# A change to a kernel

A Trainium2 kernel in raw Bass. Each change is traced through the code before it is run; then its result is given, and at the end why.

## The inputs

From the reference program:

~~~python
kernel_name = 'mk_vit_tower_d2_tok_img768_r4_90a1f1'
~~~

The reference program's inputs, by name, type and shape:

~~~text
x: float32 [64, 3, 96, 96]
L0_tok_W: float32 [192, 768]
L0_tok_b: float32 [192]
L0_tok_class_embed: float32 [1, 1, 192]
L0_tok_position_embed: float32 [1, 37, 192]
L0_attn_W_in: float32 [192, 768]
L0_attn_conv_w: float32 [384, 1, 4]
L0_attn_conv_b: float32 [384]
L0_attn_W_x: float32 [384, 44]
L0_attn_W_dt: float32 [12, 384]
L0_attn_b_dt: float32 [384]
L0_attn_A_log: float32 [384, 16]
L0_attn_Dp: float32 [384]
L0_attn_W_out: float32 [384, 192]
L0_ffn_router_w: float32 [8, 192]
L0_ffn_Wg: float32 [8, 768, 192]
L0_ffn_Wu: float32 [8, 768, 192]
L0_ffn_Wd: float32 [8, 192, 768]
L1_attn_fwd_W_in: float32 [768, 192]
L1_attn_fwd_conv_w: float32 [384, 4]
L1_attn_fwd_conv_b: float32 [384]
L1_attn_fwd_W_x: float32 [80, 384]
L1_attn_fwd_W_dt: float32 [384, 48]
L1_attn_fwd_b_dt: float32 [384]
L1_attn_fwd_A_log: float32 [384, 16]
L1_attn_fwd_D: float32 [384]
L1_attn_fwd_W_out: float32 [192, 384]
L1_attn_bwd_W_in: float32 [768, 192]
L1_attn_bwd_conv_w: float32 [384, 4]
L1_attn_bwd_conv_b: float32 [384]
L1_attn_bwd_W_x: float32 [80, 384]
L1_attn_bwd_W_dt: float32 [384, 48]
L1_attn_bwd_b_dt: float32 [384]
L1_attn_bwd_A_log: float32 [384, 16]
L1_attn_bwd_D: float32 [384]
L1_attn_bwd_W_out: float32 [192, 384]
L1_ffn_weights_in: float32 [21, 192]
L1_ffn_weights_out: float32 [21, 192]
~~~

## The kernel

This version passes the check below. Parts that the changes do not touch are left out, as marked.

~~~python
from contextlib import ExitStack
import numpy as np
import concourse.bass as bass
from concourse import mybir
F32 = mybir.dt.float32
BF16 = mybir.dt.bfloat16
ALU = mybir.AluOpType
ACT = mybir.ActivationFunctionType
AX_X = mybir.AxisListType.X
IMAGES, SIDE, PATCH, COLORS = 64, 96, 16, 3
GRID = SIDE // PATCH
PATCHES = GRID * GRID
SEQ = PATCHES + 1
TOKENS = IMAGES * SEQ
D = 192
DP = D // 2
DH = 2
# ... lines 18 to 20 left out
J = INNER // 128
STATES = 16
TAPS = 4
BC = 2 * STATES
# ... lines 25 to 27 left out
NODES = 21
# ... lines 29 to 33 left out
CHUNKS = IMAGES // CI
CT = CI * SEQ
CPATCH = CI * PATCHES
# ... lines 37 to 44 stand in the diff
V_COLS = V_ALOG + J * STATES
def imgs(ap):
    return ap.rearrange("p (i t) -> p i t", t=SEQ)
class MambaWeights:
    def __init__(self, sb, name, rank, ratio, rev):
        self.name, self.rank, self.ratio, self.rev = name, rank, ratio, rev
        self.w_in = sb(f"{name}_w_in", [DP, DH, 2 * INNER], F32)
        self.w_x = sb(f"{name}_w_x", [128, J, rank + 3 * BC], F32)
        self.w_dt = sb(f"{name}_w_dt", [rank, INNER], F32)
        self.w_out = sb(f"{name}_w_out", [128, J, D], F32)
# ... lines 55 to 61 stand in the diff
    def col(self, at, j):
        return self.vec[:, at + j:at + j + 1]
    def load(self, sp, drams, done):
        for tile, dram in zip((self.w_in, self.w_x, self.w_dt, self.w_out, self.vec), drams):
            full = (slice(None),) * len(tile.shape)
            sp.dma_start(tile[full], dram).then_inc(done, 16)
def build(nc, t):
    with ExitStack() as whole:
        def keep(name, shape, dt):
            return whole.enter_context(nc.sbuf_tensor(name, shape, dt))
        h_all = keep("h_all", [DP, DH, TOKENS], F32)
        node_all = keep("node_all", [TP, GROUPS, NODES], F32)
        ident = keep("ident", [128, 128], F32)
        rep32 = keep("rep32", [3 * BC, BC], F32)
        sel = keep("sel", [3 * BC, BC, 128], BF16)
        mean_w = keep("mean_w", [DP, DP], F32)
        eps_ln = keep("eps_ln", [128, 1], F32)
        eps_scan = keep("eps_scan", [128, 1], F32)
        one = keep("one", [128, 1], F32)
        with (
            nc.sbuf_tensor("route_all", [TP, GROUPS, EXPERTS], F32) as route_all,
        ):
            mamba_phase(nc, t, first=True, h_all=h_all, z_all=None, logits_all=route_all, ident=ident, rep32=rep32,
                        sel=sel, mean_w=mean_w, eps_ln=eps_ln, eps_scan=eps_scan, one=one)
            expert_phase(nc, t, h_all, route_all, ident, sel)
        mamba_phase(nc, t, first=False, h_all=h_all, z_all=None, logits_all=node_all, ident=ident, rep32=rep32,
                    sel=sel, mean_w=mean_w, eps_ln=eps_ln, eps_scan=eps_scan, one=one)
        tree_phase(nc, t, h_all, node_all, ident)
def since(eng, sem, n):
    if not isinstance(n, int) or n > 0:
        eng.wait_ge(sem, n)
def mamba_phase(nc, t, first, h_all, z_all, logits_all, ident, rep32, sel, mean_w, eps_ln, eps_scan, one):
    tag = "a" if first else "c"
    LOGITS = EXPERTS if first else NODES
    with ExitStack() as ctx:
        def sb(name, shape, dt):
            return ctx.enter_context(nc.sbuf_tensor(f"{tag}_{name}", shape, dt))
        def pb(name, shape, dt):
            return ctx.enter_context(nc.psum_tensor(f"{tag}_{name}", shape, dt))
        def sem(name):
            return ctx.enter_context(nc.semaphore(f"{tag}_{name}"))
        if first:
            blocks = [MambaWeights(sb, "m0", 12, True, False)]
            loads = [t["m0"]]
        else:
            blocks = [MambaWeights(sb, "mf", 48, False, False), MambaWeights(sb, "mb", 48, False, True)]
            loads = [t["mf"], t["mb"]]
        NB = len(blocks)
        UNITS = NB * CHUNKS
        w_logit = sb("w_logit", [DP, DH, LOGITS], F32)
        hc = sb("hc", [DP, DH, CT], F32)
        rank_max = max(b.rank for b in blocks)
# ... lines 114 to 130 stand in the diff
            pos = sb("pos", [DP, DH, SEQ], F32)
            clsb = sb("clsb", [DP, DH, 2], F32)
            posb = sb("posb", [DP, DH, SEQ], F32)
# ... lines 134 to 142 stand in the diff
                self.cent = sb(f"{name}_cent", [DP, DH, CT], F32)
                self.sq = sb(f"{name}_sq", [DP, DH, CT], F32)
                self.rstd = sb(f"{name}_rstd", [DP, CT], F32)
                self.z = sb(f"{name}_z", [DP, DH, CT], F32)
                self.s_mean = sem(f"{name}_s_mean")
                self.s_cent = sem(f"{name}_s_cent")
                self.s_sq = sem(f"{name}_s_sq")
                self.s_var = sem(f"{name}_s_var")
                self.s_rstd = sem(f"{name}_s_rstd")
                self.s_z = sem(f"{name}_s_z")
        before, behind = Norm("before"), Norm("behind")
        s_load = sem("s_load")
        s_set = sem("s_set")
        s_alog = sem("s_alog")
        s_seta = sem("s_seta")
        s_zero = sem("s_zero")
        s_x = sem("s_x")
        s_tok = sem("s_tok")
        s_tokh = sem("s_tokh")
        s_hc = sem("s_hc")
        s_logit = sem("s_logit")
        s_chunk = sem("s_chunk")
        s_zst = sem("s_zst")
# ... lines 166 to 170 left out
        s_xc = sem("s_xc")
# ... lines 172 to 175 left out
        s_abs = sem("s_abs")
        s_exp = sem("s_exp")
        s_low = sem("s_low")
        s_delta = sem("s_delta")
# ... lines 180 to 182 left out
        s_v = sem("s_v")
        s_dec = sem("s_dec")
        s_ve = sem("s_ve")
        s_inv = sem("s_inv")
# ... lines 187 to 200 stand in the diff
                self.u = u
                self.buf = 0 if even else 1
                self.b = blocks[0] if first or even else blocks[1]
                self.c = u if first else half
                self.opens = first or even
                self.ends = first or not even
                self.g = u * NG
# ... lines 208 to 228 left out
        def _(sp):
# ... lines 230 to 239 left out
            if first:
                def load(c):
                    sp.wait_ge(s_tok, c)
                    sp.dma_start(xin[:, :, :], t["x"][c]).then_inc(s_x, 16)
                def store(c):
                    sp.wait_ge(behind.s_z, c + 1)
                    sp.dma_start(t["z_scratch"][:, :, bass.ds(c * CT, CT)], behind.z[:, :, :]).then_inc(s_zst, 16)
# ... lines 247 to 252 left out
                sp.wait_ge(s_zst, 16 * CHUNKS)
        @block.gpsimd
        def _(pool):
            g = nc.gpsimd
# ... lines 257 to 287 stand in the diff
                    used, count = ROWS[idx - 2]
                    pe.wait_ge(used, x.u * STATES + count)
                else:
                    since(pe, s_hcm, x.u * STATES - 1 + idx)
                if idx == 0:
                    pe.wait_ge(s_parts, x.u * 5 + 5)
                mm(ps_bc[:, idx % 2, 0:CT], sel[:, n, :], parts[x.buf][:, :], start=True, stop=True).then_inc(s_bc, 1)
# ... lines 295 to 301 stand in the diff
                s = gi * NS + n
                if s == 0:
# ... lines 304 to 335 stand in the diff
                        at = half * INNER + j * 128
                        m = mm(ps[:, j, 0:CT], x.b.w_in[:, k, at:at + 128], before.z[:, k, :],
                               start=(k == 0), stop=(k == DH - 1))
# ... lines 339 to 346 stand in the diff
                pe.wait_ge(s_xpad, x.u + 1)
                project_in(x, 1, s_gp)
            def f_dbl(x):
                pe.wait_ge(s_gate, x.u + 1)
                pe.wait_ge(s_xc, x.u * J + J)
                r = x.b.rank
                for j in range(J):
                    mm(ps[0:r, 0, 0:CT], x.b.w_x[:, j, 0:r], xc[x.buf][:, j, :], start=(j == 0), stop=(j == J - 1))
                for j in range(J):
                    m = mm(ps[0:3 * BC, 1, 0:CT], x.b.w_x[:, j, r:r + 3 * BC], xc[x.buf][:, j, :],
                           start=(j == 0), stop=(j == J - 1))
                m.then_inc(s_dbl, 1)
            def f_dt(x):
                pe.wait_ge(s_dblc, x.u * 3 + 2)
                for j in range(J):
                    m = mm(ps[:, j, 0:CT], x.b.w_dt[:, j * 128:(j + 1) * 128], dtr[0:x.b.rank, :], start=True, stop=True)
# ... lines 363 to 436 stand in the diff
        @block.scalar
        def _(act):
            a = nc.scalar.activation
            act.wait_ge(s_load, 16 * N_LOAD)
            act.wait_ge(s_alog, NB)
            use_set = nc.scalar.preload_act_table_set
            use_set("natural_log_exp_and_others")
            for b in blocks:
# ... lines 445 to 475 stand in the diff
                act.wait_ge(s_dbl, x.u + 1)
                a(dtr[0:r, :], ps[0:r, 0, 0:CT], ACT.Copy).then_inc(s_dblc, 1)
                a(bc[:, :], ps[0:3 * BC, 1, 0:CT], ACT.Copy).then_inc(s_dblc, 1)
                act.wait_ge(s_dblc, x.u * 3 + 2)
                a(parts[x.buf][:, :], bc[:, :], ACT.Copy).then_inc(s_dblc, 1)
            def f_soft(x):
# ... lines 482 to 489 stand in the diff
                act.wait_ge(s_exp, x.u * 2 + 1)
                a(lnx[:, :, :], absx[:, :, :], ACT.Ln, bias=one[:, :]).then_inc(s_exp, 1)
                use_set("natural_log_exp_and_others")
            def decay(x, gi):
                b = x.b
                if gi == 0 and b is blocks[0]:
                    act.wait_ge(s_seta, NB * 2)
                if b.ratio:
                    act.wait_ge(s_suf, x.u + 1)
                    src, lo, hi, take = suffix, 0, SEQ - 1, slice(1, SEQ)
                else:
                    act.wait_ge(s_delta, x.u * 2 + 2)
# ... lines 502 to 512 stand in the diff
                        a(imgs(e[:, n, j, :])[:, :, lo:hi], imgs(src[:, j, :])[:, :, take], ACT.Exp,
                          scale=b.a[:, at:at + 1]).then_inc(s_dec, 1)
# ... lines 515 to 550 stand in the diff
            units(act, Run())
        @block.vector
        def _(dve):
            v_ = nc.vector
            dve.wait_ge(s_load, 16 * N_LOAD)
            if first:
                v_.memset(mean_w[:, :], 1.0 / D).then_inc(s_set, 1)
                v_.memset(eps_ln[:, :], EPS_LN).then_inc(s_set, 1)
                v_.memset(eps_scan[:, :], EPS_SCAN).then_inc(s_set, 1)
                v_.memset(one[:, :], 1.0).then_inc(s_set, 1)
                v_.tensor_copy(sel[:, :, :], rep32[:, :].unsqueeze(2).broadcast_to([3 * BC, BC, 128])).then_inc(s_set, 1)
                for m in range(DH):
# ... lines 563 to 569 stand in the diff
                dve.wait_ge(s_seta, NB)
# ... lines 571 to 579 stand in the diff
                v_.tensor_tensor(n.z[:, :, :], n.cent[:, :, :], n.rstd[:, :].unsqueeze(1).broadcast_to([DP, DH, CT]),
                                 ALU.mult).then_inc(n.s_z, 1)
            def here(x):
                return h_all[:, :, bass.ds(x.c * CT, CT)]
            def f_tok(x):
                if not first:
                    return
                dve.wait_ge(s_tok, x.c + 1)
                for m in range(DH):
                    tokens = h_all[:, m, bass.ds(x.c * CT, CT)].rearrange("p (i t) -> p i t", t=SEQ)
                    v_.tensor_tensor(tokens[:, :, 1:SEQ],
                                     ps[0:DP, m, 0:CPATCH].rearrange("p (i t) -> p i t", t=PATCHES),
                                     posb[:, m:m + 1, 1:SEQ].broadcast_to([DP, CI, PATCHES]), ALU.add).then_inc(s_tokh, 1)
                tokens = here(x).rearrange("p m (i t) -> p m i t", t=SEQ)
                v_.tensor_copy(tokens[:, :, :, 0:1],
                               posb[:, :, 0:1].unsqueeze(2).broadcast_to([DP, DH, CI, 1])).then_inc(s_tokh, 1)
            def f_cent(x):
# ... lines 597 to 603 stand in the diff
            def f_conv(x):
                b = x.b
                dve.wait_ge(s_xpad, x.u + 1)
                for k in range(TAPS):
# ... lines 608 to 614 stand in the diff
                            dve.wait_ge(s_conv, x.u * TAPS * J + (k - 1) * J + j + 1)
                            v_.scalar_tensor_tensor(o, src, b.conv_w(j, k), o, ALU.mult, ALU.add).then_inc(s_conv, 1)
            def f_parts(x):
                p = parts[x.buf]
# ... lines 619 to 626 left out
                dve.wait_ge(s_parts, x.u * 5 + 4)
# ... lines 628 to 635 stand in the diff
                v_.tensor_tensor(delta[:, :, :], absx[:, :, :], delta[:, :, :], ALU.subtract).then_inc(s_low, 1)
                dve.wait_ge(s_low, x.u * 2 + 2)
                dve.wait_ge(s_exp, x.u * 2 + 2)
                v_.scalar_tensor_tensor(delta[:, :, :], lnx[:, :, :], 0.0, delta[:, :, :], ALU.max,
# ... lines 640 to 646 stand in the diff
                        return ap[:, ::-1]
                    v_.tensor_tensor_scan(back(suffix[:, :, :].rearrange("p j t -> p (j t)")),
                                          back(keep_bwd[:, :, :].rearrange("p i t -> p (i t)")),
                                          back(delta[:, :, :].rearrange("p j t -> p (j t)")), 0.0,
                                          ALU.mult, ALU.add).then_inc(s_suf, 1)
                v_.tensor_tensor(dx[:, :, :], delta[:, :, :], xc[x.buf][:, :, :], ALU.mult).then_inc(s_dx, 1)
            def flat(x, ap):
                f = ap[:, :, :, :].rearrange("p n j t -> p (n j t)")
                return f[:, ::-1] if x.b.rev else f
            def row(idx):
                return ps_bc[:, idx % 2:idx % 2 + 1, 0:CT].broadcast_to([128, J, CT])
# ... lines 658 to 670 stand in the diff
                    keep_ = keep_fwd[:, :, :].rearrange("p i t -> p (i t)")
# ... lines 672 to 684 stand in the diff
                    dve.wait_ge(s_bc, x.u * (2 * STATES) + idx + 1)
# ... lines 686 to 703 stand in the diff
                        v_.tensor_tensor(hc[:, :, :], hc[:, :, :], before.z[:, :, :], ALU.add).then_inc(s_hc, 1)
                else:
                    dve.wait_ge(s_hc, base + 2)
                    v_.tensor_tensor(hc[:, :, :], hc[:, :, :], res, ALU.add).then_inc(s_hc, 1)
# ... lines 708 to 756 stand in the diff
            units(dve, Run())
def expert_phase(nc, t, h_all, route_all, ident, sel):
    with ExitStack() as ctx:
        def sb(name, shape, dt):
            return ctx.enter_context(nc.sbuf_tensor(f"b_{name}", shape, dt))
        def pb(name, shape, dt):
            return ctx.enter_context(nc.psum_tensor(f"b_{name}", shape, dt))
        def sem(name):
            return ctx.enter_context(nc.semaphore(f"b_{name}"))
        z_all = sb("z_all", [DP, DH, TOKENS], F32)
# ... lines 767 to 771 left out
        first = sb("first", [TP, GROUPS], F32)
# ... lines 773 to 790 left out
        ps_t = pb("ps_t", [128, 2 * BANK], BF16)
# ... lines 792 to 823 left out
        def _(pool):
# ... lines 825 to 829 left out
            with pool.Fori(0, EXPERTS) as e:
                with pool.Fori(0, CHUNKS // 2) as cp:
                    for i in range(2):
                        s = e * CHUNKS + cp * 2 + i
                        pool.wait_ge(s_sc, s + 1 + 1)
                        here = bass.ds((cp * 2 + i) * CT, CT)
# ... lines 836 to 839 left out
        def _(dve):
# ... lines 841 to 844 left out
            steps = [0]
            def step(ins):
                steps[0] += 1
                ins.then_inc(s_r, 1)
                dve.wait_ge(s_r, steps[0])
# ... lines 850 to 873 left out
            src = weight
            for i in range(3):
                step(v_.tensor_copy(wparts[:, :, i * BC:i * BC + EXPERTS], src[:, :, :]))
                if i < 2:
                    step(v_.tensor_tensor(left[:, :, :], src[:, :, :], wparts[:, :, i * BC:i * BC + EXPERTS],
                                          ALU.subtract))
                    src = left
# ... lines 881 to 916 left out
        def _(pe):
            mm = nc.tensor.matmul
# ... lines 919 to 928 left out
            with pe.Fori(0, PAIRS) as pair:
                for wi in range(2):
                    with pe.Fori(0, CHUNKS // 2) as cp:
                        for i in range(2):
                            c = cp * 2 + i
                            s = (pair * 2 + wi) * CHUNKS + c
                            here = bass.ds(c * CT, CT)
# ... lines 936 to 957 left out
def tree_phase(nc, t, h_all, node_all, ident):
    with ExitStack() as ctx:
        def sb(name, shape, dt):
            return ctx.enter_context(nc.sbuf_tensor(f"d_{name}", shape, dt))
        def pb(name, shape, dt):
            return ctx.enter_context(nc.psum_tensor(f"d_{name}", shape, dt))
        def sem(name):
            return ctx.enter_context(nc.semaphore(f"d_{name}"))
# ... lines 966 to 977 left out
        ps_t = [pb(f"ps_t{i}", [128, BANK], F32) for i in range(2)]
# ... lines 979 to 1004 left out
        def _(dve):
            v_ = nc.vector
            steps = [0]
            def step(ins):
                steps[0] += 1
                ins.then_inc(s_s, 1)
                dve.wait_ge(s_s, steps[0])
# ... lines 1012 to 1018 left out
            for lo, n in ((0, 1), (1, 2), (3, 4), (7, 3)):
                left, right = children(reach, lo, n)
                here = slice(lo, lo + n)
# ... lines 1022 to 1104 left out
        "rep32": np.tile(np.eye(BC, dtype=np.float32), (3, 1)),
# ... lines 1106 to 1127 left out
~~~

## The check

Each version is built for the chip and then run in the instruction-level simulator with its race detector on. The run must end, and the outputs must be finite and agree with the reference within bounds. A version can fail by a data race, a semaphore race, a deadlock, NaN or inf, wrong values, a read of memory that it has not written, or a refusal by the build. The simulator fills memory that was never written with NaN and refuses most reads of bytes that still belong to an earlier tile.

## Change 1, to the kernel above

~~~diff
--- before.py
+++ after.py
@@ -37,8 +37,9 @@
 TG = 4
 TP = CT // TG
 GROUPS = CHUNKS * TG
-NG = 4
+NG = 8
 NS = STATES // NG
+NBUF = 4
 GROUP_COLS = NS * J * CT
 BANK = 512
 V_CONV, V_CONVB, V_DTB, V_SKIP, V_ALOG = 0, J * TAPS, J * TAPS + J, J * TAPS + 2 * J, J * TAPS + 3 * J
@@ -55,7 +56,7 @@
         self.vec = sb(f"{name}_vec", [128, V_COLS], F32)
         self.a = sb(f"{name}_a", [128, J * STATES], F32)
         self.xpad = sb(f"{name}_xpad", [128, J, CI, SEQ + TAPS - 1], F32)
-        self.decay = [sb(f"{name}_decay{i}", [128, NS, J, CT], F32) for i in range(2)]
+        self.decay = [sb(f"{name}_decay{i}", [128, NS, J, CT], F32) for i in range(NBUF)]
     def conv_w(self, j, k):
         at = V_CONV + j * TAPS + k
         return self.vec[:, at:at + 1]
@@ -114,17 +115,15 @@
         gate = [sb(f"gate{i}", [128, J, CT], F32) for i in range(2)]
         xc = [sb(f"xc{i}", [128, J, CT], F32) for i in range(2)]
         parts = [sb(f"parts{i}", [3 * BC, CT], BF16) for i in range(2)]
-        conv = sb("conv", [128, J, CT], F32)
         dtr = sb("dtr", [rank_max, CT], F32)
         bc = sb("bc", [3 * BC, CT], F32)
         bcr = sb("bcr", [3 * BC, CT], F32)
         absx = sb("absx", [128, J, CT], F32)
-        relux = sb("relux", [128, J, CT], F32)
+        work = sb("work", [128, J, CT], F32)
         lnx = sb("lnx", [128, J, CT], F32)
         delta = sb("delta", [128, J, CT], F32)
         dx = sb("dx", [128, J, CT], F32)
-        val = [sb(f"val{i}", [128, NS, J, CT], F32) for i in range(2)]
-        y = sb("y", [128, J, CT], F32)
+        val = [sb(f"val{i}", [128, NS, J, CT], F32) for i in range(NBUF)]
         if first:
             w_tok = sb("w_tok", [128, PK, D], F32)
             xin = sb("xin", [128, PK, CPATCH], F32)
@@ -134,9 +133,13 @@
             keep_fwd = sb("keep_fwd", [128, NS * J * CI, SEQ], BF16)
             keep_bwd = sb("keep_bwd", [128, J * CI, SEQ], BF16)
             suffix = sb("suffix", [128, J, CT], F32)
-            inv = sb("inv", [128, NS, J, CT], F32)
+            inv = [sb(f"inv{i}", [128, NS, J, CT], F32) for i in range(2)]
+        else:
+            acc = [sb(f"acc{i}", [128, J, CT], F32) for i in range(2)]
         ps = pb("ps", [128, 3, BANK], F32)
-        ps_y = pb("ps_y", [128, J, BANK], F32)
+        ps_3 = pb("ps_3", [128, 3, BANK], F32)
+        ps_y = ps_3
+        ps_t = ps if first else ps_3
         ps_bc = pb("ps_bc", [128, 2, BANK], F32)
         class Norm:
             def __init__(self, name):
@@ -187,14 +190,15 @@
         s_scan = sem("s_scan")
         s_vr = sem("s_vr")
         s_hcm = sem("s_hcm")
+        s_pair = sem("s_pair")
         s_sum = sem("s_sum")
         s_skip = sem("s_skip")
         s_y = sem("s_y")
         s_out = sem("s_out")
         block = ctx.enter_context(nc.Block())
-        N_SETV = 8 if first else 0
+        N_SETV = 7 if first else 0
         N_LOAD = 5 * NB + (6 if first else 1)
-        N_ZERO = 7 if first else 3 * NB
+        N_ZERO = NBUF + 5 if first else (NBUF + 1) * NB
         HC_PER = 1 if first else 3
         class Unit:
             def __init__(self, u, even, half):
@@ -257,31 +261,50 @@
             for b in blocks:
                 edge = b.xpad[:, :, :, SEQ:] if b.rev else b.xpad[:, :, :, 0:TAPS - 1]
                 g.memset(edge, 0.0).then_inc(s_zero, 1)
-                for i in range(2):
+                for i in range(NBUF):
                     at = SEQ - 1 if (b.rev or b.ratio) else 0
                     col = b.decay[i][:, :, :, :].rearrange("p n j (i t) -> p (n j i) t", t=SEQ)[:, :, at:at + 1]
                     g.memset(col, 1.0 if b.ratio else 0.0).then_inc(s_zero, 1)
             if first:
                 g.memset(keep_fwd[:, :, :], 1.0).then_inc(s_zero, 1)
                 g.memset(keep_bwd[:, :, :], 1.0).then_inc(s_zero, 1)
-                pool.wait_ge(s_zero, 5)
+                pool.wait_ge(s_zero, NBUF + 3)
                 g.memset(keep_fwd[:, :, 0:1], 0.0).then_inc(s_zero, 1)
                 g.memset(keep_bwd[:, :, SEQ - 1:SEQ], 0.0).then_inc(s_zero, 1)
                 with pool.Fori(0, UNITS) as u:
                     for gi in range(NG):
                         pool.wait_ge(s_dec, (u * NG + gi + 1) * (NS * J))
                         pool.wait_ge(s_v, u * STATES + NS * (gi + 1))
-                        v = val[gi % 2][:, :, :, :].rearrange("p n j t -> p (n j t)")
-                        e = blocks[0].decay[gi % 2][:, :, :, :].rearrange("p n j t -> p (n j t)")
+                        v = val[gi % NBUF][:, :, :, :].rearrange("p n j t -> p (n j t)")
+                        e = blocks[0].decay[gi % NBUF][:, :, :, :].rearrange("p n j t -> p (n j t)")
                         g.tensor_tensor(v, v, e, ALU.mult).then_inc(s_ve, 1)
+            else:
+                def add_groups(u, buf):
+                    total = acc[buf][:, :, :].rearrange("p j t -> p (j t)")
+                    for gi in range(NG):
+                        pool.wait_ge(s_hcm, u * STATES + NS * (gi + 1))
+                        v = [val[gi % NBUF][:, n, :, :].rearrange("p j t -> p (j t)") for n in range(NS)]
+                        if gi == 0:
+                            since(pool, s_skip, (u - 1) * J)
+                            g.tensor_tensor(total, v[0], v[1], ALU.add).then_inc(s_sum, 1)
+                        else:
+                            g.tensor_tensor(v[0], v[0], v[1], ALU.add).then_inc(s_pair, 1)
+                            pool.wait_ge(s_pair, u * (NG - 1) + gi)
+                            pool.wait_ge(s_sum, u * NG + gi)
+                            g.tensor_tensor(total, total, v[0], ALU.add).then_inc(s_sum, 1)
+                add_groups(0, 0)
+                add_groups(1, 1)
+                with pool.Fori(1, UNITS // 2) as i:
+                    add_groups(i * 2, 0)
+                    add_groups(i * 2 + 1, 1)
         @block.tensor
         def _(pe):
             mm = nc.tensor.matmul
             pe.wait_ge(s_load, 16 * N_LOAD)
             since(pe, s_set, N_SETV)
-            def statistic(src, bank, done):
+            def statistic(into, src, bank, done):
                 for k in range(DH):
-                    m = mm(ps[0:DP, bank, 0:CT], mean_w[:, :], src(k), start=(k == 0), stop=(k == DH - 1))
+                    m = mm(into[0:DP, bank, 0:CT], mean_w[:, :], src(k), start=(k == 0), stop=(k == DH - 1))
                 m.then_inc(done, 1)
             def row(x, idx, n):
                 if idx >= 2:
@@ -295,7 +318,7 @@
             def b_rows(x, gi, ns=range(NS)):
                 for n in ns:
                     row(x, b_row(gi, n), gi * NS + n)
-            def c_rows(x, gi, ns):
+            def c_rows(x, gi, ns=range(NS)):
                 for n in ns:
                     row(x, c_row(gi, n), STATES + gi * NS + n)
             def add_up(x, gi, n):
@@ -304,32 +327,33 @@
                     since(pe, s_skip, x.u * J)
                 pe.wait_ge(s_hcm, x.u * STATES + s + 1)
                 for j in range(J):
-                    m = mm(ps_y[:, j, 0:CT], ident[:, :], val[gi % 2][:, n, j, :], start=(s == 0), stop=(s == STATES - 1))
+                    m = mm(ps_y[:, j, 0:CT], ident[:, :], val[gi % NBUF][:, n, j, :], start=(s == 0), stop=(s == STATES - 1))
                 if n == NS - 1:
                     m.then_inc(s_sum, 1)
-            def f_tok(x):
+            def f_tok(x, halves=range(DH)):
                 if not first:
                     return
-                pe.wait_ge(s_x, x.c * 16 + 16)
-                since(pe, s_chunk, 2 * (x.c - 1))
-                since(pe, s_abs, x.u * (2 * J))
-                for m_ in range(DH):
+                for m_ in halves:
+                    if m_ == 0:
+                        pe.wait_ge(s_x, x.c * 16 + 16)
+                        since(pe, s_chunk, 2 * (x.c - 1))
+                        since(pe, s_abs, x.u * (2 * J))
                     for k in range(PK):
                         m = mm(ps[0:DP, m_, 0:CPATCH], w_tok[:, k, m_ * DP:(m_ + 1) * DP], xin[:, k, :],
                                start=(k == 0), stop=(k == PK - 1))
-                m.then_inc(s_tok, 1)
+                if m_ == DH - 1:
+                    m.then_inc(s_tok, 1)
             def f_mean(x):
                 if x.opens:
                     if first:
                         pe.wait_ge(s_tokh, x.c * 3 + 3)
                     else:
-                        since(pe, s_hc, (x.c - 1) * HC_PER + 2)
                         since(pe, s_abs, x.u * (2 * J))
-                    statistic(lambda k: h_all[:, k, bass.ds(x.c * CT, CT)], 0, before.s_mean)
+                    statistic(ps, lambda k: h_all[:, k, bass.ds(x.c * CT, CT)], 0, before.s_mean)
             def f_var(x):
                 if x.opens:
                     pe.wait_ge(before.s_sq, x.c + 1)
-                    statistic(lambda k: before.sq[:, k, :], 1, before.s_var)
+                    statistic(ps, lambda k: before.sq[:, k, :], 1, before.s_var)
             def project_in(x, half, ready):
                 for j in range(J):
                     for k in range(DH):
@@ -339,8 +363,9 @@
                 m.then_inc(ready, 1)
             def f_xi(x):
                 pe.wait_ge(before.s_z, x.c + 1)
-                if not x.opens:
+                if first:
                     since(pe, s_chunk, x.c * 2)
+                elif not x.opens:
                     pe.wait_ge(s_abs, x.u * (2 * J))
                 project_in(x, 0, s_xi)
             def f_gate(x):
@@ -363,74 +388,69 @@
                 m.then_inc(s_dtp, 1)
             def t_out(x):
                 pe.wait_ge(s_y, x.u + 1)
-                pe.wait_ge(s_abs, (x.u + 1 + (0 if isinstance(x.u, int) and x.u == UNITS - 1 else 1)) * (2 * J))
+                if first and x.u is not UNITS - 1:
+                    pe.wait_ge(s_abs, (x.u + 2) * (2 * J))
+                    if not (isinstance(x.u, int) and x.u == UNITS - 2):
+                        pe.wait_ge(before.s_rstd, (x.c + 2) * 2 + 1)
                 for m_ in range(DH):
                     for j in range(J):
-                        m = mm(ps[0:DP, m_, 0:CT], x.b.w_out[:, j, m_ * DP:(m_ + 1) * DP], y[:, j, :],
+                        m = mm(ps_t[0:DP, m_, 0:CT], x.b.w_out[:, j, m_ * DP:(m_ + 1) * DP], work[:, j, :],
                                start=(j == 0), stop=(j == J - 1))
                 m.then_inc(s_out, 1)
             def t_mean(x):
                 if x.ends:
                     pe.wait_ge(s_hc, x.c * HC_PER + HC_PER)
-                    statistic(lambda k: hc[:, k, :], 0, behind.s_mean)
+                    statistic(ps_t, lambda k: hc[:, k, :], 0, behind.s_mean)
             def t_var(x):
                 if x.ends:
                     pe.wait_ge(behind.s_sq, x.c + 1)
-                    statistic(lambda k: behind.sq[:, k, :], 1, behind.s_var)
+                    statistic(ps_t, lambda k: behind.sq[:, k, :], 1, behind.s_var)
             def t_logits(x):
                 if not x.ends:
                     return
                 pe.wait_ge(behind.s_z, x.c + 1)
                 for q in range(TG):
                     for k in range(DH):
-                        m = mm(ps[0:TP, 2, q * LOGITS:(q + 1) * LOGITS], behind.z[:, k, q * TP:(q + 1) * TP],
+                        m = mm(ps_t[0:TP, 2, q * LOGITS:(q + 1) * LOGITS], behind.z[:, k, q * TP:(q + 1) * TP],
                                w_logit[:, k, :], start=(k == 0), stop=(k == DH - 1))
                 m.then_inc(s_logit, 1)
+            def f_tok0(x):
+                f_tok(x, range(0, 1))
+            def f_tok1(x):
+                f_tok(x, range(1, DH))
+            if first:
+                FILL = {0: ([f_tok0], [f_tok1]), 1: ([f_mean], []), 2: ([f_var], [t_out]), 3: ([], [t_mean]),
+                        4: ([t_var], []), 5: ([t_logits], [f_xi]), 6: ([f_gate], []), 7: ([f_dbl], [f_dt])}
+            else:
+                FILL = {0: ([f_mean], []), 1: ([f_var], [t_out]), 2: ([f_xi], [t_mean]), 3: ([f_gate], [t_var]),
+                        4: ([t_logits], [f_dbl]), 5: ([], [f_dt]), 6: ([], []), 7: ([], [])}
             class Run:
                 def front(self, f):
                     for step in (f_tok, f_mean, f_var, f_xi, f_gate, f_dbl, f_dt):
                         step(f)
+                def sums(self, x, gi):
+                    if first:
+                        for n in range(NS):
+                            add_up(x, gi, n)
                 def main(self, x, tail, front):
-                    def do(step, unit):
-                        if unit is not None:
-                            step(unit)
+                    def fill(steps):
+                        for step in steps:
+                            unit = front if step.__name__[0] == "f" else tail
+                            if unit is not None:
+                                step(unit)
                     b_rows(x, 0)
-                    b_rows(x, 1)
-                    do(t_out, tail)
-                    c_rows(x, 0, range(2))
-                    do(t_mean, tail)
-                    c_rows(x, 0, range(2, NS))
-                    do(t_var, tail)
-                    for n in range(NS):
-                        add_up(x, 0, n)
-                    do(t_logits, tail)
-                    b_rows(x, 2)
-                    c_rows(x, 1, range(2))
-                    do(f_tok, front)
-                    do(f_mean, front)
-                    c_rows(x, 1, range(2, NS))
-                    do(f_var, front)
-                    add_up(x, 1, 0)
-                    add_up(x, 1, 1)
-                    b_rows(x, 3, range(2))
-                    add_up(x, 1, 2)
-                    add_up(x, 1, 3)
-                    b_rows(x, 3, range(2, NS))
-                    c_rows(x, 2, range(2))
-                    do(f_xi, front)
-                    do(f_gate, front)
-                    c_rows(x, 2, range(2, NS))
-                    add_up(x, 2, 0)
-                    c_rows(x, 3, range(2))
-                    do(f_dbl, front)
-                    add_up(x, 2, 1)
-                    add_up(x, 2, 2)
-                    add_up(x, 2, 3)
-                    c_rows(x, 3, range(2, NS))
-                    do(f_dt, front)
-                    for n in range(NS):
-                        add_up(x, 3, n)
+                    if tail is not None:
+                        self.sums(tail, NG - 1)
+                    for gi in range(NG):
+                        if gi < NG - 1:
+                            b_rows(x, gi + 1)
+                        fill(FILL[gi][0])
+                        c_rows(x, gi)
+                        if gi:
+                            self.sums(x, gi - 1)
+                        fill(FILL[gi][1])
                 def last(self, x):
+                    self.sums(x, NG - 1)
                     for step in (t_out, t_mean, t_var, t_logits):
                         step(x)
             units(pe, Run())
@@ -445,31 +465,32 @@
                 a(b.a[:, :], b.a[:, :], ACT.Exp).then_inc(s_seta, 1)
             act.wait_ge(s_zero, N_ZERO)
             since(act, s_set, N_SETV)
-            def norm(n, c):
+            def norm(n, c, stat):
                 act.wait_ge(n.s_cent, c + 1)
                 a(n.sq[:, :, :], n.cent[:, :, :], ACT.Square).then_inc(n.s_sq, 1)
                 act.wait_ge(n.s_var, c + 1)
-                a(n.rstd[:, :], ps[0:DP, 1, 0:CT], ACT.Ln, bias=eps_ln[0:DP, :]).then_inc(n.s_rstd, 1)
+                a(n.rstd[:, :], stat[0:DP, 1, 0:CT], ACT.Ln, bias=eps_ln[0:DP, :]).then_inc(n.s_rstd, 1)
                 act.wait_ge(n.s_rstd, c * 2 + 1)
                 a(n.rstd[:, :], n.rstd[:, :], ACT.Exp, scale=-0.5).then_inc(n.s_rstd, 1)
             def f_norm(x):
                 if x.opens:
-                    norm(before, x.c)
+                    norm(before, x.c, ps)
             def t_norm(x):
                 if x.ends:
-                    norm(behind, x.c)
+                    norm(behind, x.c, ps_t)
             def f_xpad(x):
                 b = x.b
                 act.wait_ge(s_xi, x.u + 1)
                 inside = b.xpad[:, :, :, 0:SEQ] if b.rev else b.xpad[:, :, :, TAPS - 1:]
                 a(inside, ps[:, :, 0:CT].rearrange("p j (i t) -> p j i t", t=SEQ), ACT.Copy).then_inc(s_xpad, 1)
+            def f_gate(x):
                 act.wait_ge(s_gp, x.u + 1)
                 since(act, s_y, x.u - 1)
                 a(gate[x.buf][:, :, :], ps[:, :, 0:CT], ACT.Silu).then_inc(s_gate, 1)
             def f_xc(x):
                 for j in range(J):
                     act.wait_ge(s_conv, x.u * TAPS * J + (TAPS - 1) * J + j + 1)
-                    a(xc[x.buf][:, j, :], conv[:, j, :], ACT.Silu, bias=x.b.col(V_CONVB, j)).then_inc(s_xc, 1)
+                    a(xc[x.buf][:, j, :], work[:, j, :], ACT.Silu, bias=x.b.col(V_CONVB, j)).then_inc(s_xc, 1)
                 use_set("natural_log_exp_and_others")
             def f_dbl(x):
                 r = x.b.rank
@@ -482,8 +503,9 @@
                 act.wait_ge(s_dtp, x.u + 1)
                 for j in range(J):
                     a(absx[:, j, :], ps[:, j, 0:CT], ACT.Abs, bias=x.b.col(V_DTB, j)).then_inc(s_abs, 1)
+                act.wait_ge(s_xc, x.u * J + J)
                 for j in range(J):
-                    a(relux[:, j, :], ps[:, j, 0:CT], ACT.Relu, bias=x.b.col(V_DTB, j)).then_inc(s_abs, 1)
+                    a(work[:, j, :], ps[:, j, 0:CT], ACT.Relu, bias=x.b.col(V_DTB, j)).then_inc(s_abs, 1)
                 act.wait_ge(s_abs, x.u * 2 * J + J)
                 a(absx[:, :, :], absx[:, :, :], ACT.Exp, scale=-1.0).then_inc(s_exp, 1)
                 use_set("natural_log")
@@ -502,11 +524,12 @@
                     src = delta
                     lo, hi = (0, SEQ - 1) if b.rev else (1, SEQ)
                     take = slice(lo, hi)
-                if first or gi >= 2:
-                    since(act, s_scan, x.g + gi - 1)
                 if b.ratio:
-                    since(act, s_inv, (x.g + gi - 1) * 2)
-                e = b.decay[gi % 2]
+                    since(act, s_ve, x.g + gi - NBUF + 1)
+                    since(act, s_inv, (x.g + gi - NBUF + 1) * 2)
+                elif gi >= NBUF:
+                    act.wait_ge(s_scan, x.g + gi - NBUF + 1)
+                e = b.decay[gi % NBUF]
                 for n in range(NS):
                     for j in range(J):
                         at = j * STATES + gi * NS + n
@@ -515,36 +538,38 @@
             def inverse(x, gi):
                 if not x.b.ratio:
                     return
-                e = x.b.decay[gi % 2]
+                e, o = x.b.decay[gi % NBUF], inv[gi % 2]
                 act.wait_ge(s_dec, (x.g + gi + 1) * (NS * J))
-                since(act, s_vr, x.g + gi)
-                a(inv[:, :, :, :], e[:, :, :, :], ACT.Ln, bias=eps_scan[:, :]).then_inc(s_inv, 1)
+                since(act, s_vr, x.g + gi - 1)
+                a(o[:, :, :, :], e[:, :, :, :], ACT.Ln, bias=eps_scan[:, :]).then_inc(s_inv, 1)
                 act.wait_ge(s_inv, (x.g + gi) * 2 + 1)
-                a(inv[:, :, :, :], inv[:, :, :, :], ACT.Exp, scale=-1.0).then_inc(s_inv, 1)
+                a(o[:, :, :, :], o[:, :, :, :], ACT.Exp, scale=-1.0).then_inc(s_inv, 1)
             def first_groups(x):
                 decay(x, 0)
+                decay(x, 1)
                 inverse(x, 0)
-                decay(x, 1)
+                decay(x, 2)
+                inverse(x, 1)
+                decay(x, 3)
+            if first:
+                FILL = {1: [f_norm], 4: [t_norm], 5: [f_xpad], 6: [f_gate, f_xc], 7: [f_dbl, f_soft]}
+            else:
+                FILL = {0: [f_norm], 2: [f_xpad, t_norm], 3: [f_gate, f_xc], 4: [f_dbl], 5: [f_soft]}
             class Run:
                 def front(self, f):
-                    for step in (f_norm, f_xpad, f_xc, f_dbl, f_soft, first_groups):
+                    for step in (f_norm, f_xpad, f_gate, f_xc, f_dbl, f_soft, first_groups):
                         step(f)
                 def main(self, x, tail, front):
-                    if tail is not None:
-                        t_norm(tail)
-                    inverse(x, 1)
-                    decay(x, 2)
+                    for gi in range(NG):
+                        for step in FILL.get(gi, []):
+                            unit = front if step.__name__[0] == "f" else tail
+                            if unit is not None:
+                                step(unit)
+                        if gi + 2 < NG:
+                            inverse(x, gi + 2)
+                        if gi + NBUF < NG:
+                            decay(x, gi + NBUF)
                     if front is not None:
-                        f_norm(front)
-                    inverse(x, 2)
-                    decay(x, 3)
-                    if front is not None:
-                        f_xpad(front)
-                        f_xc(front)
-                    inverse(x, 3)
-                    if front is not None:
-                        f_dbl(front)
-                        f_soft(front)
                         first_groups(front)
                 def last(self, x):
                     t_norm(x)
@@ -563,7 +588,6 @@
                     v_.tensor_scalar(posb[:, m, 1:SEQ], pos[:, m, 1:SEQ], clsb[:, m, 1:2], None, ALU.add)
                     v_.tensor_scalar(posb[:, m, 0:1], pos[:, m, 0:1], clsb[:, m, 0:1], None,
                                      ALU.add).then_inc(s_set, 1)
-                v_.memset(y[:, 0, 0:1], 0.0).then_inc(s_set, 1)
             for b in blocks:
                 v_.tensor_scalar(b.a[:, :], b.vec[:, V_ALOG:V_COLS], LOG_RATE_MAX, None, ALU.min).then_inc(s_alog, 1)
             for b in blocks:
@@ -571,9 +595,9 @@
                 v_.tensor_scalar(b.a[:, :], b.a[:, :], -1.0, None, ALU.mult).then_inc(s_seta, 1)
             dve.wait_ge(s_zero, N_ZERO)
             since(dve, s_set, N_SETV)
-            def cent(n, c, src):
+            def cent(n, c, src, stat):
                 dve.wait_ge(n.s_mean, c + 1)
-                v_.tensor_tensor(n.cent[:, :, :], src, ps[0:DP, 0:1, 0:CT].broadcast_to([DP, DH, CT]),
+                v_.tensor_tensor(n.cent[:, :, :], src, stat[0:DP, 0:1, 0:CT].broadcast_to([DP, DH, CT]),
                                  ALU.subtract).then_inc(n.s_cent, 1)
             def norm_z(n, c):
                 dve.wait_ge(n.s_rstd, c * 2 + 2)
@@ -597,7 +621,7 @@
                 if x.opens:
                     if first:
                         dve.wait_ge(s_tokh, x.c * 3 + 3)
-                    cent(before, x.c, here(x))
+                    cent(before, x.c, here(x), ps)
             def f_z(x):
                 if x.opens:
                     norm_z(before, x.c)
@@ -608,7 +632,7 @@
                     for j in range(J):
                         at = TAPS - 1 - k if b.rev else k
                         src = b.xpad[:, j, :, at:at + SEQ]
-                        o = imgs(conv[:, j, :])
+                        o = imgs(work[:, j, :])
                         if k == 0:
                             v_.tensor_scalar(o, src, b.conv_w(j, k), None, ALU.mult).then_inc(s_conv, 1)
                         else:
@@ -628,8 +652,6 @@
                 v_.tensor_copy(p[last, :], bcr[last, :]).then_inc(s_parts, 1)
             def f_delta(x):
                 dve.wait_ge(s_exp, x.u * 2 + 1)
-                if x.b.ratio:
-                    pass
                 since(dve, s_dec, x.u * (STATES * J))
                 v_.tensor_scalar(delta[:, :, :], absx[:, :, :], 1.0, -1.0, ALU.add, ALU.add).then_inc(s_low, 1)
                 dve.wait_ge(s_low, x.u * 2 + 1)
@@ -640,7 +662,7 @@
                                         ALU.add).then_inc(s_delta, 1)
                 dve.wait_ge(s_delta, x.u * 2 + 1)
                 dve.wait_ge(s_abs, x.u * 2 * J + 2 * J)
-                v_.tensor_tensor(delta[:, :, :], delta[:, :, :], relux[:, :, :], ALU.add).then_inc(s_delta, 1)
+                v_.tensor_tensor(delta[:, :, :], delta[:, :, :], work[:, :, :], ALU.add).then_inc(s_delta, 1)
                 dve.wait_ge(s_delta, x.u * 2 + 2)
                 if x.b.ratio:
                     def back(ap):
@@ -658,13 +680,13 @@
             def b_products(x, gi):
                 if gi == 0:
                     dve.wait_ge(s_dx, x.u + 1)
-                since(dve, s_sum, x.g + gi - 1)
+                since(dve, s_sum, x.g + gi - NBUF + 1)
                 for n in range(NS):
                     idx = b_row(gi, n)
                     dve.wait_ge(s_bc, x.u * (2 * STATES) + idx + 1)
-                    v_.tensor_tensor(val[gi % 2][:, n, :, :], dx[:, :, :], row(idx), ALU.mult).then_inc(s_v, 1)
+                    v_.tensor_tensor(val[gi % NBUF][:, n, :, :], dx[:, :, :], row(idx), ALU.mult).then_inc(s_v, 1)
             def scan(x, gi):
-                v = flat(x, val[gi % 2])
+                v = flat(x, val[gi % NBUF])
                 gu = x.g + gi
                 if x.b.ratio:
                     dve.wait_ge(s_ve, gu + 1)
@@ -672,13 +694,13 @@
                     v_.tensor_tensor_scan(v, keep_, v, 0.0, ALU.mult, ALU.add).then_inc(s_scan, 1)
                     dve.wait_ge(s_scan, gu + 1)
                     dve.wait_ge(s_inv, gu * 2 + 2)
-                    v_.tensor_tensor(v, v, flat(x, inv), ALU.mult).then_inc(s_vr, 1)
+                    v_.tensor_tensor(v, v, flat(x, inv[gi % 2]), ALU.mult).then_inc(s_vr, 1)
                 else:
                     dve.wait_ge(s_v, x.u * STATES + (gi + 1) * NS)
                     dve.wait_ge(s_dec, (gu + 1) * (NS * J))
-                    v_.tensor_tensor_scan(v, flat(x, x.b.decay[gi % 2]), v, 0.0, ALU.mult, ALU.add).then_inc(s_scan, 1)
+                    v_.tensor_tensor_scan(v, flat(x, x.b.decay[gi % NBUF]), v, 0.0, ALU.mult, ALU.add).then_inc(s_scan, 1)
             def c_products(x, gi):
-                v = val[gi % 2]
+                v = val[gi % NBUF]
                 dve.wait_ge(s_vr if x.b.ratio else s_scan, x.g + gi + 1)
                 for n in range(NS):
                     idx = c_row(gi, n)
@@ -686,18 +708,17 @@
                     v_.tensor_tensor(v[:, n, :, :], v[:, n, :, :], row(idx), ALU.mult).then_inc(s_hcm, 1)
             def t_y(x):
                 dve.wait_ge(s_sum, x.g + NG)
-                since(dve, s_out, x.u)
                 for j in range(J):
-                    v_.scalar_tensor_tensor(y[:, j, :], xc[x.buf][:, j, :], x.b.col(V_SKIP, j), ps_y[:, j, 0:CT],
+                    total = ps_y[:, j, 0:CT] if first else acc[x.buf][:, j, :]
+                    v_.scalar_tensor_tensor(work[:, j, :], xc[x.buf][:, j, :], x.b.col(V_SKIP, j), total,
                                             ALU.mult, ALU.add).then_inc(s_skip, 1)
                 dve.wait_ge(s_skip, x.u * J + J)
-                v_.tensor_tensor(y[:, :, :], y[:, :, :], gate[x.buf][:, :, :], ALU.mult).then_inc(s_y, 1)
+                v_.tensor_tensor(work[:, :, :], work[:, :, :], gate[x.buf][:, :, :], ALU.mult).then_inc(s_y, 1)
             def t_hc(x):
                 dve.wait_ge(s_out, x.u + 1)
-                res = ps[0:DP, 0:DH, 0:CT]
+                res = ps_t[0:DP, 0:DH, 0:CT]
                 base = x.c * HC_PER
                 if x.opens:
-                    since(dve, s_chunk, 2 * x.c)
                     v_.tensor_tensor(hc[:, :, :], here(x), res, ALU.add).then_inc(s_hc, 1)
                     if not first:
                         dve.wait_ge(s_hc, base + 1)
@@ -708,49 +729,46 @@
             def t_cent(x):
                 if x.ends:
                     dve.wait_ge(s_hc, x.c * HC_PER + HC_PER)
-                    cent(behind, x.c, hc[:, :, :])
+                    cent(behind, x.c, hc[:, :, :], ps_t)
             def t_z(x):
                 if x.ends:
-                    if first:
-                        since(dve, s_zst, 16 * x.c)
                     norm_z(behind, x.c)
                     v_.tensor_copy(here(x), hc[:, :, :]).then_inc(s_chunk, 1)
             def t_store(x):
                 if x.ends:
                     dve.wait_ge(s_logit, x.c + 1)
                     v_.tensor_copy(logits_all[:, bass.ds(x.c * TG, TG), :],
-                                   ps[0:TP, 2, 0:TG * LOGITS].rearrange("p (q e) -> p q e", e=LOGITS)).then_inc(s_chunk, 1)
+                                   ps_t[0:TP, 2, 0:TG * LOGITS].rearrange("p (q e) -> p q e", e=LOGITS)).then_inc(s_chunk, 1)
+                    dve.wait_ge(s_chunk, x.c * 2 + 2)
+                    if first:
+                        dve.wait_ge(s_zst, 16 * x.c + 16)
+            if first:
+                FILL = {0: ([], [t_y], [f_tok]), 1: ([], [], [f_cent]), 2: ([], [], [f_z]), 3: ([], [t_hc], []),
+                        4: ([t_cent], [], [t_z]), 5: ([], [], [t_store]), 6: ([], [f_conv], []),
+                        7: ([], [], [f_parts, f_delta])}
+            else:
+                FILL = {0: ([], [t_y], [f_cent]), 1: ([], [], [f_z]), 2: ([], [t_hc], []), 3: ([t_cent], [f_conv], []),
+                        4: ([t_z], [], [t_store]), 5: ([], [], [f_parts]), 6: ([], [], [f_delta])}
             class Run:
                 def front(self, f):
                     for step in (f_tok, f_cent, f_z, f_conv, f_parts, f_delta):
                         step(f)
                 def main(self, x, tail, front):
-                    def do(step, unit):
-                        if unit is not None:
-                            step(unit)
+                    def fill(steps):
+                        for step in steps:
+                            unit = front if step.__name__[0] == "f" else tail
+                            if unit is not None:
+                                step(unit)
                     b_products(x, 0)
-                    do(t_y, tail)
-                    b_products(x, 1)
-                    do(t_hc, tail)
-                    scan(x, 0)
-                    do(t_cent, tail)
-                    c_products(x, 0)
-                    do(t_z, tail)
-                    b_products(x, 2)
-                    do(t_store, tail)
-                    scan(x, 1)
-                    do(f_tok, front)
-                    c_products(x, 1)
-                    do(f_cent, front)
-                    b_products(x, 3)
-                    do(f_z, front)
-                    scan(x, 2)
-                    do(f_conv, front)
-                    c_products(x, 2)
-                    scan(x, 3)
-                    c_products(x, 3)
-                    do(f_parts, front)
-                    do(f_delta, front)
+                    for gi in range(NG):
+                        ahead, between, after = FILL.get(gi, ([], [], []))
+                        fill(ahead)
+                        if gi < NG - 1:
+                            b_products(x, gi + 1)
+                        fill(between)
+                        scan(x, gi)
+                        c_products(x, gi)
+                        fill(after)
                 def last(self, x):
                     for step in (t_y, t_hc, t_cent, t_z, t_store):
                         step(x)
~~~

### Trace

1. Hunks in order.
- NG 4→8, so NS = 16/8 = 2; NBUF = 4 added.
- `decay` list 2→4 buffers per block.
- `conv`, `relux`, `y` become one buffer `work`; `val` 2→4.
- `inv` becomes two buffers (first phase); `acc` two buffers (second phase); `ps_3` replaces `ps_y`; `ps_t` is `ps` in the first phase and `ps_3` in the second.
- `s_pair` added; N_SETV 8→7; N_ZERO becomes NBUF+5 or (NBUF+1)*NB.
- Pool: memset loop, buffer indices, and a new `add_groups` for the second phase.
- PE: `statistic` takes its bank tensor, `f_tok` is split, the waits of `f_mean`, `f_xi`, `t_out` change, and the steps are reordered through FILL.
- ACT: `norm` argument, `f_gate` split off, Relu into `work` after `s_xc`, new decay and inverse waits, FILL.
- DVE: memset of `y` gone, `work` in conv, delta and y, new `b_products` wait, waits on `s_out`, `s_chunk`, `s_zst` removed or moved, FILL.

2. Sizes. Decay per block was 2 × 4 states, now 4 × 2: equal bytes. `val` is the same, and `inv` is 1 × 4 states against 2 × 2: equal. `conv` and `y` go, and the second phase gains two `acc` of the same shape. PSUM is 3 + 3 + 2 = 8 banks, which matches the 8 banks of 2 KiB that the Trainium skill's PSUM page gives. No growth that matters.

3. Setup counts. First-phase zeroing: 1 edge + 4 decay columns + 2 keeps = 7 = NBUF+3 before the last two, 9 = NBUF+5 in all. Second: (1+4)·2 = 10 = (NBUF+1)·NB. DVE setup: four memsets, one `sel`, two `posb` increments = 7. All agree.

4. Does sharing `work` lose data? `f_conv` writes it, ACT `f_xc` reads after `s_conv`, Relu writes after `act.wait_ge(s_xc, x.u * J + J)`, `f_delta` reads after `s_abs`, `t_y` writes later on the DVE after `f_delta` has waited on `s_delta`, and `t_out` reads after `s_y`. The next `f_conv` stands behind `t_hc`, which has `dve.wait_ge(s_out, x.u + 1)`: gi 3 before gi 6 in the first phase, gi 2 before gi 3 in the second. Closed.

5. Four-deep rings. `b_products(x, gi)` waits `s_sum` ≥ x.g+gi−3, which is group gi−4 summed, the former owner of `val[gi % 4]`. A ratio decay waits `s_ve` ≥ x.g+gi−3 and `s_inv` ≥ twice that: both readers of the old decay buffer are done. `inverse` waits `s_vr` ≥ x.g+gi−1: group gi−2 has finished with `inv[gi % 2]`. In `main`, ACT issues `inverse(gi+2)` and then `decay(gi+4)`, both needing only group gi, so ACT does not block itself. Closed.

6. Rows. PE issues b0, then b(gi+1), c(gi) for each gi; DVE consumes b0, then b(gi+1), c(gi). The definitions of `b_row`, `c_row` and `ROWS` are left out; the old printed order (b0 b1 c0 b2 c1 b3 c2 c3) has the same form. No conflict is visible.

7. Which units do `tail` and `front` name? The body of `units` is left out, but the waits fix it. `f_gate` on ACT reuses `gate[x.buf]` of unit u−2 and waits `s_y` ≥ u−1. `t_out` waits for `s_abs` of (u+2) units, that is, up to tail+1, and for `before.s_rstd` ≥ (x.c+2)·2+1, the Ln of chunk tail+2. So tail = x−1 and front = x+1, and in the first phase c = u (`self.c = u if first else half`).

8. Who increments `s_chunk`? The printed increments are in `t_z` (`v_.tensor_copy(here(x), hc[:, :, :]).then_inc(s_chunk, 1)`) and in `t_store`: two per finished chunk. The new `dve.wait_ge(s_chunk, x.c * 2 + 2)` right after the store of chunk c confirms a count starting at 0 with two per chunk. `t_store` itself needs `dve.wait_ge(s_logit, x.c + 1)`, hence PE's `t_logits` of that chunk.

9. Question: can `f_xi` in the first phase be satisfied? The lines now read: `if first:` / `since(pe, s_chunk, x.c * 2)`. Formerly this wait ran only for `not x.opens`, which in the second phase is an odd unit u = 2c+1, whose tail is 2c−1 and ends chunk c−1; there 2c means "tail stored". In the first phase every unit opens, so the wait is new there. Front = x+1 gives 2(x+1), which demands that chunk x itself has been stored.
- Prologue, `front(0)`: 0, skipped by `since`.
- `main(0, None, 1)`: PE at gi 5 issues b6, c5, sums(4), then `f_xi(1)`, which waits `s_chunk` ≥ 2. Chunk 0's `t_z` and `t_store` occur only when unit 0 is a tail, in `main(1, 0, 2)`. `s_chunk` is 0.
- PE stops there. The b7 rows come at PE gi 6, so DVE stops at gi 6 in `b_products(x, 7)` waiting for `s_bc`. ACT, reaching `f_xpad(1)`, waits for `s_xi` ≥ 2. Pool waits for `s_v` of group 7. SP can satisfy none of these.
PE's queue cannot go round the wait, and `t_logits(0)` stands behind it on the same engine. The cycle is closed.

10. Is there a second instance? `f_tok0` now sits at gi 0, and for m_ == 0 it still has `since(pe, s_chunk, 2 * (x.c - 1))`. With front c = 2 in `main(1, 0, 2)` this asks for 2, chunk 0 stored. The store needs `t_logits(0)` at PE gi 5, behind `f_tok0`. The old code put `t_logits` of the tail before `f_tok`. So this wait would stop unit 1 even if step 9 did not stop unit 0.

11. Could an unseen increment of `s_chunk` rescue both? The old second-phase `f_xi` wait and the old `t_hc` wait (`since(dve, s_chunk, 2 * x.c)`) both match a count with no initial credit, and all DVE steps that touch it are printed. Nothing printed supports a credit.

12. Does something else fail before gi 5 of the first unit? `f_tok0(1)` waits `s_abs` ≥ 6, so ACT has read `ps` before it is overwritten. `f_mean(1)` waits `s_tokh` ≥ 6, and `f_var(1)` waits `before.s_sq`, which follows the read of bank 0 by `f_cent`. `ps_3` is touched by PE alone, since `t_y` has not run. `sums(x, 0)` has `s_skip` wait 0. Each access there is ordered by a printed wait.

13. Second phase, briefly: `add_groups` uses SBUF operands only, as GpSimd requires, and waits on `s_pair` and `s_sum` between its dependent adds, as the Trainium skill's GPSIMD page asks across its cores. It is not reached.

14. Weighing: two waits on `s_chunk` in the first phase ask for a chunk whose `t_logits` lies later on the same PE queue. The first met is `f_xi(1)` in `main(0)`, on every schedule. The forecast is a deadlock, before any output is finished.

Verdict before the run: it deadlocks (chance of passing: 5 in 100).

### Result

The version deadlocked.

~~~text
DeadlockException: Deadlock detected!
simulate(): machine quiescent with 54 timeline(s) still parked — deadlock:
  core 0 I-1299: parked on SemWait { wait: SyncWait { sync_type: semaphore, id: 124, ant_name: Some("a_s_xi"), wait_mode: sem_ge_imm, wait_value: Some(2), wait_reg: None }, receive_overhead_ns: 8 }
  core 0 I-186: parked on SemWait { wait: SyncWait { sync_type: semaphore, id: 141, ant_name: Some("a_s_v"), wait_mode: sem_ge_reg, wait_value: None, wait_reg: Some("Pool_tmp_183") }, receive_overhead_ns: 35 }
  core 0 I-2180: parked on SemWait { wait: SyncWait { sync_type: semaphore, id: 140, ant_name: Some("a_s_bc"), wait_mode: sem_ge_imm, wait_value: Some(27), wait_reg: None }, receive_overhead_ns: 7 }
[cut]
~~~

## Trying a fix

Steps 9 and 10 found it: `a_s_xi` 2 (I-1299), `a_s_bc` 27 (I-2180) and Pool's `a_s_v` stand behind `f_xi`; the rest is cut. Each wait needs one chunk less. Separately, second-phase `f_z(front)` overwrites `before.z` before `t_hc(tail)` adds it; `t_hc` goes first.

~~~diff
--- before.py
+++ after.py
@@ -337,5 +337,5 @@
                     if m_ == 0:
                         pe.wait_ge(s_x, x.c * 16 + 16)
-                        since(pe, s_chunk, 2 * (x.c - 1))
+                        since(pe, s_chunk, 2 * (x.c - 2))
                         since(pe, s_abs, x.u * (2 * J))
                     for k in range(PK):
@@ -365,5 +365,5 @@
                 pe.wait_ge(before.s_z, x.c + 1)
                 if first:
-                    since(pe, s_chunk, x.c * 2)
+                    since(pe, s_chunk, 2 * (x.c - 1))
                 elif not x.opens:
                     pe.wait_ge(s_abs, x.u * (2 * J))
@@ -748,5 +748,5 @@
                         7: ([], [], [f_parts, f_delta])}
             else:
-                FILL = {0: ([], [t_y], [f_cent]), 1: ([], [], [f_z]), 2: ([], [t_hc], []), 3: ([t_cent], [f_conv], []),
+                FILL = {0: ([], [t_y], [f_cent]), 1: ([], [], [t_hc, f_z]), 2: ([], [], []), 3: ([t_cent], [f_conv], []),
                         4: ([t_z], [], [t_store]), 5: ([], [], [f_parts]), 6: ([], [], [f_delta])}
             class Run:
~~~

`f_xi` now waits for the store of the tail, whose `t_logits` stands earlier on PE; `f_tok0` waits for the tail before that. In the second phase `t_out` precedes `t_hc` without needing `f_z`. The main risk is the left-out order of `load` and `store` on SP: if `load(c + 2)` stands behind `store(c)`, `f_tok0` starves on `s_x` and the run deadlocks again. The remaining printed waits trace through. Chance of passing: 66 in 100.

The patched version failed with a data race.

~~~text
RaceCondition: Single-core race (core 0)
WRITE(c_before_z) without proper synchronization with prior op READ(c_before_z) which is DVE instruction #1280, but this WRITE is only synchronized with DVE instructions through #1279.
Prior Instruction I-5750 : DVE TensorTensor wait:S[c_s_hc]>=R[DVE_tmp_5747] out=[dt.float32@c_hc_set:[[592, 96], [1, 592]]] in=[dt.float32@c_hc_set:[[592, 96], [1, 592]], dt.float32@c_before_z_set:[[592, 96], [1, 592]]] op=AluOpType.add  update:S[c_s_hc]++1
Current Instruction I-5756 : DVE TensorTensor wait:S[c_before_s_rstd]>=R[DVE_tmp_5753] out=[dt.float32@c_before_z_set:[[592, 96], [1, 592]]] in=[dt.float32@c_before_cent_set:[[592, 96], [1, 592]], dt.float32@c_before_rstd_set:[[296, 96], [0, 2], [1, 296]]] op=AluOpType.mult  update:S[c_before_s_z]++1
~~~

### A second try, on top of the first

The first fault is gone: the deadlock on `a_s_xi` no longer shows and the run reaches the second phase. The first patch fell short there. The message gives the prior READ of `c_before_z` as DVE #1280, I-5750, which is `t_hc` adding `before.z` into `hc`. The WRITE, I-5756, is `norm_z` in `f_z`, waiting only on `c_before_s_rstd`; it is synchronized with the DVE only through #1279. The old `f_mean` had `since(pe, s_hc, (x.c - 1) * HC_PER + 2)`, which carried this order through PE; change 1 removed it. It cannot return, since PE issues `f_mean(front)` before `t_out(tail)`, which `t_hc` needs. A repair must make the DVE see that add finished, count `base + 2`, before `f_z`. Waiting in `t_hc` right after the add does so.

~~~diff
--- before.py
+++ after.py
@@ -724,4 +724,5 @@
                         dve.wait_ge(s_hc, base + 1)
                         v_.tensor_tensor(hc[:, :, :], hc[:, :, :], before.z[:, :, :], ALU.add).then_inc(s_hc, 1)
+                        dve.wait_ge(s_hc, base + 2)
                 else:
                     dve.wait_ge(s_hc, base + 2)
~~~

The add increments `s_hc` to `base + 2`, so the new wait depends only on the instruction before it and cannot deadlock; `f_z` then starts after the read. The odd unit already waits for the same count, so the arithmetic agrees. What remains is another unordered reuse in the second phase or the tree phase that this race hid. The reuses of `work`, `dx`, `acc`, `val` and `ps_3` trace as ordered. Chance of passing: 83 in 100.

The patched version passed the check.

The run confirms the patched version in the simulator; it was not run on a chip. The patch cures the deadlock and gives `t_hc`'s add an explicit end before `f_z`. The new `f_tok` wait adds order that `s_abs` already carries; deleting it would do. Moving `t_hc` gives up that part of the FILL order. "The remaining printed waits trace through" was false, as the race showed. The order on SP was a guess at left-out lines. The first try ran the move without the new wait and raced; no run tested the new wait without the move.

## Why change 1 failed

The rule comes from the code: a count needing later work of the same queue never arrives. Before the change, `if not x.opens:` kept the `f_xi` wait out of the first phase, and PE issued the tail's `t_logits` ahead of `f_tok`. The `f_xi` wait still has to order `t_store`'s read of `ps` bank 2; asking for the current tail does that. A chip would hang too; the Trainium skill's page on hangs lists unsatisfiable semaphore waits as a cause.

The race concerns a second rule. By the printed FILL, change 1 ran `f_z` of the next chunk before `t_hc` added the old one's `before.z`; the values follow from the code, and no run showed them wrong. The first try restored the old order of the two, but put `t_hc` directly ahead of `f_z`, without the waits that had stood between them before change 1: the write after a read then had no semaphore between them. So the race was set off by the first try's move, with the `f_mean` wait already gone. The detector asks for such a wait even on one engine; program order alone did not satisfy it. The DVE's queue is strict FIFO and issues the read first, so once `t_hc` stands ahead of `f_z` the added wait may do no more than satisfy the detector; no run shows wrong values without it.

The trace in hindsight. Step 9 decided it. Step 10's second cycle is real by the code (`main(1)`: front c = 2 needs 2), though no run tested it alone; the patched version lowers that wait by one chunk. Step 5 is false in "both needing only group gi": `inverse(gi+2)` also waits `s_dec` for group gi+2, harmlessly, since that decay stands earlier on ACT. Step 13 looked only at `add_groups` and passed over the reuse of `before.z`. Step 7's tail and front rest on the left-out body of `units`; step 6 on left-out row maps; step 12's `s_abs` 6 on J = 3, not printed. Step 11 trusts that left-out lines add no `s_chunk` increment; the hang settles that doubt and step 7's pairing for unit 0.

To carry over. When pipeline steps are reordered or a wait's guard is widened, substitute the unit numbers of the first few main trips into each wait and check that the increments it needs do not depend, directly or through another engine, on work that stands later on the same engine's queue. When a wait is removed, list each buffer reuse it ordered, those within one engine included.
